# A change to a kernel

A Trainium2 kernel in raw Bass. Each change is traced through the code before it is run; then its result is given, and at the end why.

## The inputs

The reference program's inputs, by name, type and shape:

~~~text
x: float32 [2, 2048, 512]
ctx_1024: float32 [2, 77, 512]
mask_1x1xSxS2_ik0: int32 [1, 1, 2048, 77]
L0_attn_W_in: float32 [512, 2048]
L0_attn_b_in: float32 [2048]
L0_attn_W_xproj: float32 [1024, 32]
L0_attn_b_xproj: float32 [32]
L0_attn_W_dt: float32 [1024, 1024]
L0_attn_b_dt: float32 [1024]
L0_attn_W_out: float32 [1024, 512]
L0_attn_b_out: float32 [512]
L0_attn_A_log: float32 [1024, 16]
L0_attn_D_param: float32 [1024]
L0_xattn_wq_w: float32 [512, 512]
L0_xattn_wq_b: float32 [512]
L0_xattn_wk_w: float32 [512, 512]
L0_xattn_wk_b: float32 [512]
L0_xattn_wv_w: float32 [512, 512]
L0_xattn_wv_b: float32 [512]
L0_xattn_wo_w: float32 [512, 512]
L0_xattn_wo_b: float32 [512]
L0_ffn_W1: float32 [512, 2048]
L0_ffn_b1: float32 [2048]
L0_ffn_quantum_phases: float32 [2048]
L0_ffn_quantum_weights_real: float32 [2048]
L0_ffn_quantum_weights_imag: float32 [2048]
L0_ffn_W2: float32 [2048, 512]
L0_ffn_b2: float32 [512]
~~~

## The kernel

This version passes the check below. Parts that the changes do not touch are left out, as marked.

~~~python
import math
from contextlib import ExitStack
import concourse.bass as bass
from concourse import mybir
FP32 = mybir.dt.float32
FP16 = mybir.dt.float16
INT32 = mybir.dt.int32
ALU = mybir.AluOpType
ACT = mybir.ActivationFunctionType
AXIS_X = mybir.AxisListType.X
P = 128
BATCH, SEQ, D = 2, 2048, 512
TOKENS = BATCH * SEQ
KD = D // P
INNER, NSTATE = 1024, 16
NJ = INNER // P
CTX = 77
HEADS = 16
DK = D // HEADS
# ... lines 20 to 22 left out
CHUNKS = TOKENS // TC
# ... lines 24 to 26 left out
UNSCALE = 1.0 / W_SCALE
# ... lines 28 to 31 left out
TS = 512
NC = TOKENS // TS
PER_SEQ = SEQ // TS
QUADS = 4
PAIRS = NJ * 8
TOTAL = NC * PAIRS
H_GROUPS = 4
SUMS_BEHIND = 5
OUT_TILES = 16
W_OUT_AT, OUT_AT = 15, 24
def pieces_before(n):
    return n * (NJ * 3 + 1) + (2 if n else 0)
class Plan:
    def __init__(self, n):
        self.n = n
        self.base = max(n - 1, 0) * PAIRS
# ... lines 48 to 61 left out
        at, places = start, {}
        for name in self.order:
            long = name in ("dt4", "dt5", "dt6", "dt7") and 2 <= n < NC - 1 or name == "dt3" and 3 <= n < NC - 1
            count = 2 if name[0] in "uz" else 4 if long else 3
            places[name] = tuple(range(at, at + count))
            at += count
# ... lines 68 to 73 left out
class OutTile:
    def __init__(self, i):
        at = OUT_AT + i // 2 * 5 + i % 2 * 3
        self.pieces = {at + n: ks for n, ks in enumerate(((0, 4), (4, NJ)) if i % 2 else ((0, 3), (3, 6), (6, NJ)))}
        self.first, self.last = at, max(self.pieces)
OUTS = [OutTile(i) for i in range(OUT_TILES)]
def k_range(kn, places, place):
    cuts = {1: (0, kn), 2: (0, kn // 2, kn), 3: (0, 3, 6, kn), 4: (0, 2, 4, 6, kn)}[len(places)]
    i = places.index(place)
    return cuts[i], cuts[i + 1]
PLANS = [Plan(n) for n in range(NC)]
def producing(pair):
    c = pair // PAIRS
    return [(plan, pair - plan.base) for plan in PLANS[c:c + 2]]
def selective_scan_phase(nc, a):
    with ExitStack() as ctx:
        def sb(name, shape, dt=FP32):
            return ctx.enter_context(nc.sbuf_tensor(name, shape, dt))
        def ps(name, shape):
            return ctx.enter_context(nc.psum_tensor(name, shape, FP32))
        def sem(name):
            return ctx.enter_context(nc.semaphore(name))
# ... lines 96 to 100 left out
        w_xp = [sb(f"w_xp_{n}", [P, NJ, 2 * NSTATE], FP16) for n in ("high", "low")]
        b_in = sb("b_in", [P, 2 * NJ])
        b_dt = sb("b_dt", [P, NJ])
        b_xp = sb("b_xp", [2 * NSTATE, 1])
        d_skip = sb("d_skip", [P, NJ])
        decay = sb("decay", [P, NJ * NSTATE])
        carry = sb("carry", [P, NJ * NSTATE])
        zero = sb("zero", [P, 1])
        spread = sb("spread", [P, QUADS, P], FP16)
        gather = sb("gather", [P, QUADS, 32])
        spread_bc = sb("spread_bc", [2 * NSTATE, 2, P])
        x_t = sb("x_t", [P, 2, TS])
        x16 = [sb(f"x_{n}", [P, KD, TS], FP16) for n in ("high", "low")]
        u = sb("u", [P, NJ, TS])
        u16 = [sb(f"u_{n}", [P, NJ, TS], FP16) for n in ("high", "low")]
        zs = sb("zs", [P, 2, TS])
        w_xp32 = zs[:, 0, 0:NJ * 2 * NSTATE].rearrange("p (k n) -> p k n", k=NJ)
        uz = sb("uz", [P, 2, 2, TS])
        soft = sb("soft", [P, 2, TS])
        dt = sb("dt", [P, 2, TS])
        dt16 = sb("dt16", [P, 2, NJ, TS], FP16)
        dtu16 = sb("dtu16", [P, 2, NJ, TS], FP16)
# ... lines 123 to 128 stand in the diff
        y_ps = ps("y_ps", [P, TS])
        pj = ps("pj", [P, TS])
        s_w = [sem(f"a_weights_{n}_loaded") for n in range(6)]
        s_wh, s_wl = sem("a_weights_high"), sem("a_weights_low")
        s_small, s_const, s_decay = sem("a_small_loaded"), sem("a_constants"), sem("a_decay_ready")
        s_x = [sem("a_x_first_half"), sem("a_x_second_half")]
        s_xh, s_xl = sem("a_x_high"), sem("a_x_low")
        s_pj, s_ev = sem("a_projected"), sem("a_evacuated")
        s_us, s_uh, s_ul, s_uout = sem("a_u_silu"), sem("a_u_high"), sem("a_u_low"), sem("a_u_stored")
        s_zs, s_zout = sem("a_z_silu"), sem("a_z_stored")
        s_sexp, s_soft, s_dt, s_dtu = sem("a_soft_exp"), sem("a_soft_ln"), sem("a_dt_ready"), sem("a_dtu_ready")
        s_dhi, s_dlo = sem("a_dt_high"), sem("a_dt_low")
# ... lines 141 to 146 stand in the diff
        s_yout = [sem("a_y_stored_even"), sem("a_y_stored_odd")]
        s_wor, s_woh, s_wol = (sem(f"a_w_out_{n}") for n in ("loaded", "high", "low"))
        s_bcst, s_brep, s_crep = sem("a_bc_stored"), sem("a_b_replicated"), sem("a_c_replicated")
        s_yraw = [sem(f"a_y_tile_loaded_{g}") for g in range(4)]
        s_yh, s_yl, s_op, s_oe = sem("a_y_high"), sem("a_y_low"), sem("a_out_projected"), sem("a_out_evacuated")
        s_first = sem("a_first_rows_loaded")
        s_fb = sem("a_first_bias_added")
        s_ost = [sem("a_out_stored_even"), sem("a_out_stored_odd")]
# ... lines 155 to 158 left out
        stages = (h[:, 0, :, :], h[:, 1, :, :],
                  dt16[:, :, :, :].rearrange("p s j t -> p (s j t)").bitcast(FP32),
                  dtu16[:, :, :, :].rearrange("p s j t -> p (s j t)").bitcast(FP32),
                  h[:, 2, :, :], uz[:, :, :, :].rearrange("p s w t -> p (s w) t"))
        pieces = []
        for n, (name, cols) in enumerate((("w_in", slice(0, 512)), ("w_in", slice(512, 1024)),
                                          ("w_dt", slice(0, 512)), ("w_dt", slice(512, 1024)),
                                          ("w_in", slice(1024, 1536)), ("w_in", slice(1536, 2048)))):
            w, kn = (w_in, KD) if name == "w_in" else (w_dt, NJ)
            where = (slice(None), slice(None), cols)
# ... lines 169 to 178 stand in the diff
            def next_x(n, part):
                sp.wait_ge(s_xl, 2 * n + part)
                load_x(n, part, x_t)
            def store_u(n, part):
                sp.wait_ge(s_uh, 2 * n + part + 1)
                sp.dma_start(a["u_t"].rearrange("(j p) t -> p j t", p=P)[:, 4 * part:4 * part + 4, n * TS:(n + 1) * TS],
                             u[:, 4 * part:4 * part + 4, :]).then_inc(s_uout, 16)
            def store_z(n, pair):
                sp.wait_ge(s_zs, 4 * n + pair + 1)
                sp.dma_start(a["z_t"].rearrange("(j p) t -> p j t", p=P)[:, 2 * pair:2 * pair + 2, n * TS:(n + 1) * TS],
                             zs[:, :, :]).then_inc(s_zout, 16)
            def load_u(c, j):
# ... lines 191 to 194 left out
                sp.dma_start(uz[:, n % 2, 0, :], a["u_t"][j * P:(j + 1) * P, c * TS:(c + 1) * TS]).then_inc(s_ux[n % 2], 16)
            def load_z(c, j):
# ... lines 197 to 200 left out
                sp.dma_start(uz[:, n % 2, 1, :], a["z_t"][j * P:(j + 1) * P, c * TS:(c + 1) * TS]).then_inc(s_zx[n % 2], 16)
            def store_y(n):
                c, j = n // NJ, n % NJ
                sp.wait_ge(s_y, n + 1)
                sp.dma_start(a["y_t"][j * P:(j + 1) * P, c * TS:(c + 1) * TS], uz[:, n % 2, 1, :]).then_inc(s_yout[n % 2], 16)
            def replicate_bc(n):
# ... lines 207 to 209 left out
                if n >= 2:
                    sp.wait_ge(s_m1, (n - 1) * PAIRS)
                    sp.wait_ge(s_hc, (n - 1) * PAIRS)
                for w, (dst, done) in enumerate(((b_rep, s_brep), (c_rep, s_crep))):
                    for r in range(P // NSTATE):
                        sp.dma_start(dst[r * NSTATE:(r + 1) * NSTATE, n % 2, :], a["bc"][n, w * NSTATE:(w + 1) * NSTATE, :])\
                            .then_inc(done, 16)
# ... lines 217 to 223 left out
            sp.dma_start(decay[:, :], a["a_log"]).then_inc(s_small, 16)
# ... lines 225 to 243 left out
                store_y(1)
                load_u(0, 3)
                load_z(0, 3)
                store_z(0, 3)
                next_x(1, 1)
                store_y(2)
            def step(c, j):
# ... lines 251 to 256 stand in the diff
                    next_x(c + 1, 0)
                if j == 1:
                    store_z(c, 2)
                if j == 2:
                    store_z(c, 3)
                if more or j == 0:
                    store_y(c * NJ + j - 1)
                if more:
                    if j == 6:
                        replicate_bc(c + 1)
                    if j == 2:
                        next_x(c + 1, 1)
                    if j == 4:
                        store_u(c + 1, 0)
                    if j == 5:
# ... lines 272 to 277 stand in the diff
                    sp.wait_ge(s_wol, i + 1)
                else:
                    sp.wait_ge(s_yl, 2 * (i - 3))
                for r in range(2):
                    sp.dma_start(w_out_raw[:, 2 * g + r, :].rearrange("p (q t) -> p q t", q=4),
                                 a["y_t"].rearrange("(j p) t -> p j t", p=P)[:, 4 * r:4 * r + 4, i * P:(i + 1) * P])\
                        .then_inc(s_yraw[g], 16)
            def store_out_tile(i):
                sp.wait_ge(s_oe, i + 1)
                sp.dma_start(a["o"][i * P:(i + 1) * P, :], zs[:, i % 2, :]).then_inc(s_ost[i % 2], 16)
            def last_chunk(s):
                if s == OUT_AT - 2:
                    sp.wait_ge(s_pj, pieces_before(NC))
                    sp.wait_ge(s_dtu, NC * NJ)
                    sp.wait_ge(s_uout, 16 * 2 * NC)
# ... lines 293 to 296 left out
                    sp.wait_ge(s_xl, 2 * NC)
# ... lines 298 to 310 left out
            for c in range(NC):
                for j in range(4 if c == 0 else 0, NJ):
                    step(c, j)
                    if c == NC - 2 and j == 6:
                        sp.wait_ge(s_pj, PLANS[NC - 1].index("u7") + 1)
                        sp.dma_start(w_out_raw, a["w_out"].rearrange("(k p) n -> p k n", p=P)).then_inc(s_wor, 16)
                    if c == NC - 1:
# ... lines 318 to 323 left out
            store_y(NC * NJ - 1)
            for q in range(2):
                sp.wait_ge(s_yout[q], 16 * NC * NJ // 2)
        @block.tensor
        def _(pe):
            def rep_dt(pair):
                c, j, p = place(pair)
                n = c * NJ + j
# ... lines 332 to 344 stand in the diff
                    pe.wait_ge(s_dlo, c * NJ + j + 1)
                if pair >= 1:
                    pe.wait_ge(s_m1, pair)
                for s in range(2):
                    for o in range(2):
                        i = 2 * (p % 2) + o
                        last = nc.tensor.matmul(u_ps[:, o, :], spread[32 * i:32 * i + 32, p // 2, :],
                                                dtu16[32 * i:32 * i + 32, s, j, :], start=(s == 0), stop=(s == 1))
                last.then_inc(s_du, 1)
            def sums(g):
                c, j, q = g // 32, g % 32 // 4, g % 4
                if g < TOTAL // 2 - 1:
# ... lines 357 to 364 left out
                for i in range(4):
                    last = nc.tensor.matmul(y_ps[32 * i:32 * i + 32, :], gather[:, q, :], h[:, g % H_GROUPS, i, :],
# ... lines 367 to 374 left out
            def project(plan, name, w, col, x, k0, k1, kn, dst, width=P, free=None):
# ... lines 376 to 378 left out
                for k in range(k0, k1):
                    last = split_product(nc, dst, [part[:, k, col:col + width] for part in w],
# ... lines 381 to 386 left out
            def produce(plan, s):
# ... lines 388 to 402 left out
                if s in plan.bc:
                    pe.wait_ge(s_ul, 2 * n + 1 + min(plan.bc.index(s), 1))
                    project(plan, "bc", w_xp, 0, u16, *k_range(NJ, plan.bc, s), NJ, pj[0:2 * NSTATE, :], 2 * NSTATE)
            def keep_awake():
                pe.wait_ge(s_ev, pieces_before(NC))
                for k in range(6):
                    nc.tensor.matmul(pj[:, :], w_out[0][:, 0, 0:P], w_out[0][:, 0, :], start=True, stop=True)
            def out_piece(i, s):
                out = OUTS[i]
                k0, k1 = out.pieces[s]
                if s == out.first:
                    if i == 0:
                        pe.wait_ge(s_ev, pieces_before(NC))
# ... lines 416 to 421 left out
                for k in range(k0, k1):
                    tokens = slice(k % 4 * P, k % 4 * P + P)
# ... lines 424 to 434 left out
            for t in range(NJ):
                if t % 4 == 0:
                    pe.wait_ge(s_wl, 1 + t // 4)
                dst = r_ps[:, t, :] if t < 4 else u_ps[:, t - 4, :] if t < 6 else y_ps[:, :] if t == 6 else pj[:, :]
# ... lines 439 to 442 left out
            dt0_ps, bc_ps = r_ps[:, 0, :], r_ps[0:2 * NSTATE, 1, :]
            half = NJ // 2
            pe.wait_ge(s_ul, 1)
            pe.wait_ge(s_wl, 4)
            project(first, "dt0", w_dt, 0, u16, 0, half, NJ, dt0_ps, free=1)
            project(first, "bc", w_xp, 0, u16, 0, half, NJ, bc_ps, 2 * NSTATE, free=2)
            pe.wait_ge(s_ul, 2)
            project(first, "dt0", w_dt, 0, u16, half, NJ, NJ, dt0_ps)
            project(first, "bc", w_xp, 0, u16, half, NJ, NJ, bc_ps, 2 * NSTATE)
            project(first, "dt1", w_dt, P, u16, 0, half, NJ, pj[:, :], free=NJ)
# ... lines 453 to 461 stand in the diff
                if pair + 2 < TOTAL:
                    rep_dtu(pair + 2)
                for plan, s in producing(pair):
                    produce(plan, s)
                s = pair - (NC - 1) * PAIRS
                if PLANS[-1].dt[-1][-1] - PAIRS < s < OUT_AT:
                    if s == PLANS[-1].dt[-1][-1] - PAIRS + 1:
# ... lines 469 to 475 left out
                if pair + 2 < TOTAL:
                    rep_dt(pair + 2)
            sums(TOTAL // 2 - 2)
            sums(TOTAL // 2 - 1)
        @block.scalar
        def _(act):
# ... lines 482 to 488 left out
            def weights_high(n):
                act.wait_ge(s_w[n], 16)
                nc.scalar.activation(pieces[n][2], pieces[n][0], ACT.Copy, scale=W_SCALE).then_inc(s_wh, 1)
            def evacuate_u(plan, t):
# ... lines 493 to 497 left out
                nc.scalar.activation(u[:, t, :], pj[:, :], ACT.Identity, bias=b_in[:, t:t + 1], scale=UNSCALE)\
                    .then_inc(s_ev, 1)
            def silu_u(plan, t):
                tiles = slice(t - 1, t + 1)
# ... lines 502 to 504 left out
            def u_high(n, part):
                tiles = slice(4 * part, 4 * part + 4)
# ... lines 507 to 512 left out
            def evacuate_z(plan, t):
# ... lines 514 to 517 left out
                nc.scalar.activation(zs[:, t % 2, :], pj[:, :], ACT.Identity, bias=b_in[:, NJ + t:NJ + t + 1],
                                     scale=UNSCALE).then_inc(s_ev, 1)
# ... lines 520 to 523 left out
            def evacuate_bc(plan, src):
                act.wait_ge(s_pj, plan.index("bc") + 1)
                if plan.n >= 2:
                    act.wait_ge(s_bcst, 16 * (plan.n - 1))
                nc.scalar.activation(bc[:, :], src, ACT.Identity, bias=b_xp[:, 0:1], scale=UNSCALE).then_inc(s_ev, 1)
            def evacuate_b(plan, src):
                act.wait_ge(s_pj, plan.index("B") + 1)
                nc.scalar.activation(b_rep[:, 0, :], src, ACT.Copy).then_inc(s_ev, 1)
            def evacuate_c(plan, src):
                act.wait_ge(s_pj, plan.index("C") + 1)
# ... lines 534 to 539 stand in the diff
                nc.scalar.activation(dt[:, g % 2, :], src, ACT.Relu, bias=b_dt[:, t:t + 1], scale=UNSCALE)
                nc.scalar.activation(soft[:, g % 2, :], src, ACT.Abs, bias=b_dt[:, t:t + 1], scale=UNSCALE)\
                    .then_inc(s_ev, 1)
            def softplus(plan, t):
                g = plan.n * NJ + t
                act.wait_ge(s_ev, plan.index(f"dt{t}") + 1)
                nc.scalar.activation(soft[:, g % 2, :], soft[:, g % 2, :], ACT.Exp, scale=-1.0).then_inc(s_sexp, 1)
                act.wait_ge(s_sexp, g + 1)
                nc.scalar.activation(soft[:, g % 2, :], soft[:, g % 2, :], ACT.Ln, bias=1.0).then_inc(s_soft, 1)
            def dt_high(plan, t):
# ... lines 550 to 552 left out
                    act.wait_ge(s_wl, 6)
                if n:
                    act.wait_ge(s_rep, (n - 1) * PAIRS + 8 * t + 8)
                    act.wait_ge(s_du, (n - 1) * PAIRS + 8 * t + 8)
                nc.scalar.activation(dt16[:, 0, t, :], dt[:, g % 2, :], ACT.Copy)
                nc.scalar.activation(dtu16[:, 0, t, :], soft[:, g % 2, :], ACT.Copy).then_inc(s_dhi, 1)
            def exps(pair):
                c, j, p = place(pair)
# ... lines 561 to 571 stand in the diff
            def skip(n):
                act.wait_ge(s_ux[n % 2], 16 * (n // 2 + 1))
                nc.scalar.activation(uz[:, n % 2, 0, :], uz[:, n % 2, 0, :], ACT.Copy,
                                     scale=d_skip[:, n % NJ:n % NJ + 1]).then_inc(s_skip, 1)
            def before_exps(plan, s):
                for t in range(NJ):
                    if plan.n and s == plan.u[t][-1]:
                        evacuate_u(plan, t)
# ... lines 580 to 583 left out
                if plan.bc and s == plan.bc[-1]:
                    evacuate_bc(plan, pj[0:2 * NSTATE, :])
# ... lines 586 to 601 left out
            def w_out_high(q):
                if q == 0:
                    act.wait_ge(s_wor, 16)
                    act.wait_ge(s_pj, PLANS[NC - 1].index("z7") + 1)
                rows = slice(2 * q, 2 * q + 2)
                nc.scalar.activation(w_out[0][:, rows, :], w_out_raw[:, rows, :], ACT.Copy, scale=W_SCALE).then_inc(s_woh, 1)
            def y_high(i):
                g = i % 4
                if i == 0:
                    act.wait_ge(s_pj, pieces_before(NC))
# ... lines 612 to 615 left out
            def evacuate_out(i):
                act.wait_ge(s_op, i + 1)
                if i == 2:
                    act.wait_ge(s_zout, 16 * 4 * NC)
                if i >= 4:
                    act.wait_ge(s_ost[i % 2], 16 * (i // 2 - 1))
                nc.scalar.activation(zs[:, i % 2, :], pj[:, :], ACT.Copy, scale=UNSCALE).then_inc(s_oe, 1)
            first = PLANS[0]
            def evacuate_first_u(t):
                act.wait_ge(s_pj, t + 1)
                src = r_ps[:, t, :] if t < 4 else u_ps[:, t - 4, :] if t < 6 else y_ps[:, :] if t == 6 else pj[:, :]
                nc.scalar.activation(u[:, t, :], src, ACT.Silu, bias=b_in[:, t:t + 1], scale=UNSCALE).then_inc(s_ev, 1)
# ... lines 628 to 632 left out
            nc.scalar.activation(w_xp[0][:, :, :], w_xp32[:, :, :], ACT.Copy, scale=W_SCALE).then_inc(s_wh, 1)
            nc.scalar.activation(decay[:, :], decay[:, :], ACT.Exp).then_inc(s_decay, 1)
# ... lines 635 to 645 left out
            evacuate_dt(first, 0, r_ps[:, 0, :])
            softplus(first, 0)
            evacuate_bc(first, r_ps[0:2 * NSTATE, 1, :])
            dt_high(first, 0)
            evacuate_b(first, r_ps[:, 2, :])
            evacuate_c(first, r_ps[:, 3, :])
            act.wait_ge(s_decay, 2)
            exps(0)
            exps(1)
            weights_high(5)
            for pair in range(TOTAL):
                for plan, s in producing(pair):
                    before_exps(plan, s)
                s = pair - (NC - 1) * PAIRS
                for i in range(2, OUT_TILES):
                    if s == OUTS[i].last:
# ... lines 662 to 668 stand in the diff
                    after_exps(plan, q)
                if W_OUT_AT <= s < W_OUT_AT + 4:
                    w_out_high(s - W_OUT_AT)
                for i in range(OUT_TILES):
                    if s == OUTS[i].first - 2:
                        y_high(i)
        @block.vector
        def _(dve):
            def weights_low(high, stage, low, n):
                dve.wait_ge(s_wh, n + 1)
                nc.vector.scalar_tensor_tensor(low, stage, W_SCALE, high, ALU.mult, ALU.subtract).then_inc(s_wl, 1)
            def dbu(pair):
                c, j, p = place(pair)
# ... lines 682 to 685 left out
                elif pair % PAIRS == 0:
                    dve.wait_ge(s_brep, 16 * (P // NSTATE) * c)
                if g >= H_GROUPS:
                    dve.wait_ge(s_sum, g - H_GROUPS + 1)
                o = 2 * (pair % 2)
                nc.vector.tensor_tensor(h[:, g % H_GROUPS, o:o + 2, :], u_ps[:, :, :],
                                        b_rep[:, c % 2:c % 2 + 1, :].broadcast_to([P, 2, TS]), ALU.mult).then_inc(s_m1, 1)
            def scans(pair):
                c, j, p = place(pair)
# ... lines 695 to 707 stand in the diff
                nc.vector.tensor_tensor(uz[:, n % 2, 1, :], y_ps[:, :], uz[:, n % 2, 1, :], ALU.mult).then_inc(s_y, 1)
            def w_out_low(q):
                dve.wait_ge(s_woh, q + 1)
                rows = slice(2 * q, 2 * q + 2)
                nc.vector.scalar_tensor_tensor(w_out[1][:, rows, :], w_out_raw[:, rows, :], W_SCALE, w_out[0][:, rows, :],
                                               ALU.mult, ALU.subtract).then_inc(s_wol, 1)
            def x0_tile(i):
                dve.wait_ge(s_op, i + 1)
                if i == 0:
                    dve.wait_ge(s_first, 32)
                nc.vector.scalar_tensor_tensor(a["x0"][:, i, :], pj[:, :], UNSCALE, a["x0"][:, i, :], ALU.mult, ALU.add)\
# ... lines 719 to 725 left out
            nc.vector.tensor_scalar(decay[:, :], decay[:, :], -1.0, None, ALU.mult).then_inc(s_decay, 1)
# ... lines 727 to 733 left out
            nc.vector.tensor_tensor(dt[:, 0, :], dt[:, 0, :], soft[:, 0, :], ALU.add).then_inc(s_dt, 1)
            dve.wait_ge(s_dt, 1)
            nc.vector.tensor_tensor(soft[:, 0, :], dt[:, 0, :], u[:, 0, :], ALU.mult).then_inc(s_dtu, 1)
            dve.wait_ge(s_dhi, 1)
            nc.vector.tensor_tensor(dt16[:, 1, 0, :], dt[:, 0, :], dt16[:, 0, 0, :], ALU.subtract)
# ... lines 739 to 741 left out
            for pair in range(TOTAL):
                if pair + 1 < TOTAL:
# ... lines 744 to 747 left out
                s = pair - (NC - 1) * PAIRS
# ... lines 749 to 758 left out
            dve.wait_ge(s_carry, TOTAL)
            rows = h[:, (TOTAL - 1) // 2 % H_GROUPS, 2:4, :]
            nc.vector.tensor_tensor(rows, rows, c_rep[:, (NC - 1) % 2:(NC - 1) % 2 + 1, :].broadcast_to([P, 2, TS]), ALU.mult)\
                .then_inc(s_hl, 1)
            gate(NC * NJ - 1)
        @block.gpsimd
        def _(pool):
            def x_low(n, part):
                pool.wait_ge(s_xh, 2 * n + part + 1)
                ks = slice(2 * part, 2 * part + 2)
                nc.gpsimd.tensor_tensor(x16[1][:, ks, :], x_t[:, :, :], x16[0][:, ks, :], ALU.subtract).then_inc(s_xl, 1)
            def u_low(n, part, t0, t1):
                pool.wait_ge(s_uh, 2 * n + part + 1)
                tiles = slice(4 * part + t0, 4 * part + t1)
# ... lines 773 to 775 left out
            def dt_and_dtu(plan, t):
                g = plan.n * NJ + t
                pool.wait_ge(s_soft, g + 1)
                nc.gpsimd.tensor_tensor(dt[:, g % 2, :], dt[:, g % 2, :], soft[:, g % 2, :], ALU.add).then_inc(s_dt, 1)
                pool.wait_ge(s_dt, g + 1)
                pool.wait_ge(s_uh, 2 * plan.n + t // 4 + 1)
                nc.gpsimd.tensor_tensor(soft[:, g % 2, :], dt[:, g % 2, :], u[:, t, :], ALU.mult).then_inc(s_dtu, 1)
            def dt_low(plan, t):
                g = plan.n * NJ + t
                pool.wait_ge(s_dhi, g + 1)
                nc.gpsimd.tensor_tensor(dt16[:, 1, t, :], dt[:, g % 2, :], dt16[:, 0, t, :], ALU.subtract)
                nc.gpsimd.tensor_tensor(dtu16[:, 1, t, :], soft[:, g % 2, :], dtu16[:, 0, t, :], ALU.subtract)\
                    .then_inc(s_dlo, 1)
            def weigh(pair):
                c, j, p = place(pair)
                pool.wait_ge(s_carry, pair + 1)
                if pair == 0:
                    pool.wait_ge(s_ev, PLANS[0].index("C") + 1)
                elif pair % PAIRS == 0:
                    pool.wait_ge(s_crep, 16 * (P // NSTATE) * c)
                o = 2 * (pair % 2)
# ... lines 797 to 802 stand in the diff
                    if n and s == plan.x[part] + 1:
                        x_low(n, part)
                    if n and s == plan.u_high[part] + 1:
                        u_low(n, part, 0, 2)
                    if n and s == plan.u_high[part] + 2:
                        u_low(n, part, 2, 4)
                for t in range(NJ):
                    if n == 0 and t == 0:
# ... lines 811 to 821 left out
            nc.gpsimd.memset(zero[:, :], 0.0).then_inc(s_const, 1)
            nc.gpsimd.memset(spread[:, :, :], 0.0).then_inc(s_const, 1)
            x_low(0, 0)
            for i in range(4):
                pool.wait_ge(s_const, 2 + i)
                nc.gpsimd.affine_select(out=spread[:, :, :], in_=spread[:, :, :], compare_op=ALU.not_equal, fill=1.0,
                                        base=-32 * i, pattern=[[-8, QUADS], [-1, 8], [0, NSTATE]], channel_multiplier=1)\
# ... lines 829 to 831 left out
            nc.gpsimd.affine_select(out=spread_bc[:, :, :], in_=spread_bc[:, :, :], compare_op=ALU.not_equal, fill=1.0,
                                    base=0, pattern=[[-NSTATE, 2], [0, 8], [-1, NSTATE]], channel_multiplier=1)\
# ... lines 834 to 837 left out
            nc.gpsimd.affine_select(out=gather[:, :, :], in_=gather[:, :, :], compare_op=ALU.is_ge, fill=0.0,
                                    base=0, pattern=[[P, QUADS], [-NSTATE, 32]], channel_multiplier=1).then_inc(s_const, 1)
            pool.wait_ge(s_const, 10)
            nc.gpsimd.affine_select(out=gather[:, :, :], in_=gather[:, :, :], compare_op=ALU.is_ge, fill=0.0,
                                    base=NSTATE - 1, pattern=[[-P, QUADS], [NSTATE, 32]], channel_multiplier=-1)\
                .then_inc(s_const, 1)
            nc.gpsimd.memset(a["ident"][:, :], 0.0).then_inc(a["s_ident"], 1)
            pool.wait_ge(a["s_ident"], 1)
            nc.gpsimd.affine_select(out=a["ident"][:, :], in_=a["ident"][:, :], compare_op=ALU.not_equal, fill=1.0,
                                    base=0, pattern=[[-1, P]], channel_multiplier=1).then_inc(a["s_ident"], 1)
            pool.wait_ge(s_dt, 1)
            pool.wait_ge(s_dtu, 1)
            pool.wait_ge(s_dlo, 1)
# ... lines 851 to 856 stand in the diff
                for i in range(OUT_TILES):
                    for r in range(2):
                        if s == OUTS[i].first - 2 + r:
                            y_low(i, r)
                if s == OUT_AT:
                    pool.wait_ge(s_pj, pieces_before(NC))
                    nc.gpsimd.memset(a["kv_inputs"][-1], 1.0).then_inc(a["s_ones"], 1)
                if s == OUT_AT - 2:
                    pool.wait_ge(s_xl, 2 * NC)
# ... lines 866 to 873 left out
TWO_PI = 2.0 * math.pi
# ... lines 875 to 877 left out
def attention_ffn_phase(nc, a):
    with ExitStack() as ctx:
        def sb(name, shape, dt=FP32):
            return ctx.enter_context(nc.sbuf_tensor(name, shape, dt))
        def ps(name, shape):
            return ctx.enter_context(nc.psum_tensor(name, shape, FP32))
        def sem(name):
            return ctx.enter_context(nc.semaphore(name))
        ident = a["ident"]
        w_out = sb("w_out", [P, 2, NJ, D], FP16)
        w_q = sb("w_q", [P, 2, KD, D], FP16)
        w_o = sb("w_o", [P, 2, KD, D], FP16)
# ... lines 890 to 892 left out
        rows = sb("rows", [P, 3, D])
# ... lines 894 to 903 left out
        y16 = sb("y16", [P, 2, NJ, TC], FP16)
# ... lines 905 to 908 left out
        xa16 = sb("xa16", [P, 2, KD, TC], FP16)
        q_t = sb("q_t", [P, KD, TC])
        x2_16 = sb("x2_16", [P, 2, KD, TC], FP16)
# ... lines 912 to 922 left out
        act16 = sb("act16", [P, 2, NF, TC], FP16)
# ... lines 924 to 998 left out
        def _(sp):
# ... lines 1000 to 1012 left out
            def store_projection(i, src):
                sp.wait_ge(s_oe, i + 1)
                load(a["o"].rearrange("(t p) d -> p t d", p=P)[:, EARLY_OUT * NT + i:EARLY_OUT * NT + i + 1, :],
                     src.unsqueeze(1), s_ost)
# ... lines 1017 to 1023 left out
            def first():
# ... lines 1025 to 1030 left out
                for n, name in enumerate(("b_out", "b_o", "b_2")):
                    load(rows[:, n, :], a[name].broadcast_to([P, D]), s_rows)
# ... lines 1033 to 1083 left out
        def _(pe):
            mm = nc.tensor.matmul
            def transposes(src, dst, done):
# ... lines 1087 to 1089 left out
                last.then_inc(done, 1)
# ... lines 1091 to 1135 left out
            def values(batch, ks, bias):
# ... lines 1137 to 1139 left out
                if bias:
# ... lines 1141 to 1161 left out
            def scores(c, t, batch, lanes, ops):
# ... lines 1163 to 1170 left out
                for i in range(HU):
                    for lane in lanes:
                        rows_of = slice(lane * DK, (lane + 1) * DK)
# ... lines 1174 to 1298 left out
        def _(act):
            def weights_high(n):
# ... lines 1301 to 1309 left out
                nc.scalar.activation(pieces[n][2], pieces[n][0], ACT.Copy, scale=W_SCALE).then_inc(s_whi, 1)
            def deviation(n, i, count):
                act.wait_ge(s_mv[n], count)
                nc.scalar.activation(std[:, i, :], mv[:, i, :, 1], ACT.Sqrt, bias=eps[:, 0:1]).then_inc(s_sd[n], 1)
# ... lines 1314 to 1323 left out
            def queries_out(c, tiles):
                for t in tiles:
# ... lines 1326 to 1329 left out
                    nc.scalar.activation(q_t[:, t, :], sps_by_k[:, t, :], ACT.Identity, bias=b_q[:, t:t + 1],
                                         scale=UNSCALE * DK ** -0.5).then_inc(s_q, 1)
# ... lines 1332 to 1338 left out
            def out_evacuated(i, psum):
# ... lines 1340 to 1342 left out
                nc.scalar.activation(o_out[:, :] if i < OPS_FIRST * NT else out_ring[i % NT], psum[:, i % NT, :], ACT.Copy,
                                     scale=UNSCALE).then_inc(s_oe, 1)
            def ring_stored(m):
                act.wait_ge(s_ost, (m + 1) * NT * 16)
            def keys_out():
                act.wait_ge(s_kvp, 1)
                for t in range(KD):
                    last = nc.scalar.activation(k_t[:, :, t, :], keys_psum(t).rearrange("p (b n) -> p b n", b=BATCH),
                                                ACT.Identity, bias=a["b_k"][:, t:t + 1])
# ... lines 1352 to 1356 left out
            def hid_out(b, n):
                act.wait_ge(s_actl, b * NU + max(n - 2, 0))
                act.wait_ge(s_hp, b * NF + 2 * n + 2)
                for i in range(2):
                    f = 2 * n + i
                    nc.scalar.activation(arg[:, n % 3, i, :], fps[:, n % 2, i, :], ACT.Identity,
                                         bias=turns[:, f:f + 1], scale=UNSCALE * 0.1 / TWO_PI)
                for i in range(2):
                    f = 2 * n + i
                    last = nc.scalar.activation(hid[:, n % 3, i, :], fps[:, n % 2, i, :], ACT.Identity,
                                                bias=b_1[:, f:f + 1], scale=UNSCALE)
                last.then_inc(s_h, 1)
            def sine(b, n):
                act.wait_ge(s_fr, b * NU + n + 1)
                nc.scalar.activation(arg[:, n % 3, :, :], arg[:, n % 3, :, :], ACT.Sin, scale=6.283185).then_inc(s_sin, 1)
# ... lines 1372 to 1376 left out
            def exps(c, t):
                act.wait_ge(s_sma, c * NT * 2 + 2 * t + 2)
                nc.scalar.activation(pr[:, t, :, :], pr[:, t, :, :], ACT.Exp).then_inc(s_pexp, 1)
# ... lines 1380 to 1386 left out
            def values_high(c, t):
# ... lines 1388 to 1390 left out
                tokens = slice(t * P, (t + 1) * P)
                nc.scalar.activation(xa16[:, 0, :, tokens], tr_of_tile[:, t, :, :], ACT.Copy).then_inc(s_av, 1)
            def first():
# ... lines 1394 to 1422 left out
                nc.scalar.activation(tmp[:, 0:2, :], tmp[:, 0:2, :], ACT.Sin, scale=6.283185).then_inc(s_par, 1)
# ... lines 1424 to 1518 left out
        def _(dve):
# ... lines 1520 to 1524 left out
            def weights_low(n):
# ... lines 1526 to 1529 left out
                nc.vector.scalar_tensor_tensor(pieces[n][3], pieces[n][0], W_SCALE, pieces[n][2], ALU.mult, ALU.subtract)\
                    .then_inc(s_wlo, 1)
            def low_of(src, dst, high_done, count, done):
                dve.wait_ge(high_done, count)
                nc.vector.tensor_tensor(dst[:, 1, :, :], src, dst[:, 0, :, :], ALU.subtract).then_inc(done, 1)
            def residual_wo(c, par, t):
# ... lines 1536 to 1540 left out
                nc.vector.scalar_tensor_tensor(x2[:, par, t, :], sps[:, t, :], UNSCALE, x1[:, par, t, :], ALU.mult, ALU.add)\
                    .then_inc(s_rwo, 1)
            def residual_w2(d, par):
                dve.wait_ge(s_xb2, d + 1)
                for t in range(NT):
                    dve.wait_ge(s_w2, d * NT + t + 1)
                    nc.vector.scalar_tensor_tensor(x2[:, par, t, :], nat[:, t, :], UNSCALE, x2[:, par, t, :], ALU.mult, ALU.add)\
# ... lines 1548 to 1560 left out
            def normalize(n, i, c, x, into=None):
# ... lines 1562 to 1564 left out
                for t in range(NT):
                    nc.vector.tensor_scalar((x if into is None else into)[:, t, :], x[:, t, :], mv[:, i, t, 0:1], rstd[:, i, t:t + 1],
                                            ALU.subtract, ALU.mult).then_inc(s_x[n], 1)
            def fraction(b, n):
                dve.wait_ge(s_h, b * NU + n + 1)
                nc.vector.tensor_scalar(whole[:, n % 2, :, :], arg[:, n % 3, :, :], ROUND, ROUND, ALU.add, ALU.subtract)\
# ... lines 1571 to 1574 left out
            def mix(b, n):
                dve.wait_ge(s_sin, b * NU + n + 1)
                for i in range(2):
                    f = 2 * n + i
                    nc.vector.scalar_tensor_tensor(hid[:, n % 3, i, :], arg[:, n % 3, i, :], gain[:, f:f + 1],
                                                   hid[:, n % 3, i, :], ALU.mult, ALU.add).then_inc(s_mix, 1)
# ... lines 1581 to 1584 left out
            def mask(c):
                dve.wait_ge(s_mask, (c + 1) * 16)
                nc.vector.tensor_scalar(cap[:, :, :], mask_i[:, :, :], 0.0, KEPT, ALU.not_equal, ALU.mult).then_inc(s_cap, 1)
                dve.wait_ge(s_cap, c * 2 + 1)
                nc.vector.tensor_scalar(cap[:, :, :], cap[:, :, :], MASKED, None, ALU.add).then_inc(s_cap, 1)
            def masked(c, t, lanes):
                for lane in lanes:
# ... lines 1592 to 1595 left out
                    nc.vector.tensor_tensor(pr[:, t, HU * lane:HU * (lane + 1), :],
                                            sps[:, unit % 2, 0:HU * CTX].rearrange("p (h k) -> p h k", k=CTX),
                                            cap[:, t:t + 1, :].broadcast_to([P, HU, CTX]), ALU.min).then_inc(s_sc, 1)
# ... lines 1599 to 1601 left out
            def less_maximum(c, t):
                dve.wait_ge(s_sma, c * NT * 2 + 2 * t + 1)
                nc.vector.tensor_tensor(pr[:, t, :, :], pr[:, t, :, :],
                                        smax[:, t, :].unsqueeze(2).broadcast_to([P, HEADS, CTX]), ALU.subtract)\
                    .then_inc(s_sma, 1)
            def exp_sums(c, t):
                dve.wait_ge(s_pexp, c * NT + t + 1)
                nc.vector.tensor_reduce(ssum[:, t, :], pr[:, t, :, :], AXIS_X, ALU.add).then_inc(s_ss, 1)
            def probabilities(c, t):
# ... lines 1611 to 1613 left out
                nc.vector.tensor_tensor(pr[:, t, :, :], pr[:, t, :, :],
                                        sinv[:, t, :].unsqueeze(2).broadcast_to([P, HEADS, CTX]), ALU.mult).then_inc(s_pn, 1)
            def values_low(c, t):
                dve.wait_ge(s_av, c * NT + t + 1)
                tokens = slice(t * P, (t + 1) * P)
                nc.vector.tensor_tensor(xa16[:, 1, :, tokens], tr_of_tile[:, t, :, :], xa16[:, 0, :, tokens], ALU.subtract)\
                    .then_inc(s_avl, 1)
            def first():
# ... lines 1622 to 1627 left out
                nc.vector.tensor_scalar(b_q[:, :], b_q[:, :], DK ** -0.5, None, ALU.mult).then_inc(s_bq, 1)
# ... lines 1629 to 1644 left out
                link(nc.vector.tensor_scalar(tmp[:, 2, :], theta[:, :], 1.0 / TWO_PI, ROUND, ALU.mult, ALU.add))
                link(nc.vector.tensor_scalar(tmp[:, 2, :], tmp[:, 2, :], ROUND, None, ALU.subtract))
                link(nc.vector.scalar_tensor_tensor(theta[:, :], tmp[:, 2, :], -6.28125, theta[:, :], ALU.mult, ALU.add))
                link(nc.vector.scalar_tensor_tensor(theta[:, :], tmp[:, 2, :], -(TWO_PI - 6.28125), theta[:, :], ALU.mult, ALU.add))
                link(nc.vector.tensor_scalar(turns[:, :], theta[:, :], 1.0 / TWO_PI, None, ALU.mult))
                link(nc.vector.tensor_scalar(tmp[:, 0, :], turns[:, :], 0.25, None, ALU.add))
                link(nc.vector.tensor_copy(tmp[:, 1, :], turns[:, :]))
                for i in range(2):
                    link(nc.vector.tensor_scalar(tmp[:, 2, :], tmp[:, i, :], ROUND, ROUND, ALU.add, ALU.subtract))
# ... lines 1654 to 1657 left out
                link(nc.vector.scalar_tensor_tensor(turns[:, :], b_1[:, :], 0.1 / TWO_PI, turns[:, :], ALU.mult, ALU.add))
# ... lines 1659 to 1664 left out
                link(nc.vector.tensor_tensor(tmp[:, 0, :], tmp[:, 0, :], w_re[:, :], ALU.mult))
                link(nc.vector.tensor_tensor(tmp[:, 1, :], tmp[:, 1, :], w_im[:, :], ALU.mult))
                link(nc.vector.tensor_tensor(tmp[:, 0, :], tmp[:, 0, :], tmp[:, 1, :], ALU.add))
                link(nc.vector.tensor_scalar(tmp[:, 0, :], tmp[:, 0, :], 0.1, None, ALU.mult))
                nc.vector.tensor_tensor(gain[:, :], tmp[:, 0, :], w_im[:, :], ALU.mult).then_inc(s_parv, 1)
# ... lines 1670 to 1778 left out
        def _(pool):
            def row(n):
                return rows[:, n:n + 1, :].broadcast_to([P, NT, D])
            def o_bias(c):
                pool.wait_ge(s_oin, c * 16)
                nc.gpsimd.tensor_tensor(o_in[:, :, :], o_in[:, :, :], row(0), ALU.add).then_inc(s_ob, 1)
            def x1_sum(c, par):
                pool.wait_ge(s_ob, c)
                pool.wait_ge(s_xin, c * 16)
                nc.gpsimd.tensor_tensor(x1[:, par, :, :], x1[:, par, :, :], o_in[:, :, :], ALU.add).then_inc(s_x1, 1)
            def x1_bias(c, par):
                pool.wait_ge(s_x1tp, c + 1)
                nc.gpsimd.tensor_tensor(x1[:, par, :, :], x1[:, par, :, :], row(1), ALU.add).then_inc(s_xb1, 1)
            def x2_bias(b, par):
                pool.wait_ge(s_x2tp, b + 1)
                nc.gpsimd.tensor_tensor(x2[:, par, :, :], x2[:, par, :, :], row(2), ALU.add).then_inc(s_xb2, 1)
# ... lines 1795 to 1828 left out
def program(nc, a):
    with ExitStack() as ctx:
        def sb(name, shape, dt=FP32):
            return ctx.enter_context(nc.sbuf_tensor(name, shape, dt))
        region = sb("region", [P, 8 * 2 * 2048], FP16)
# ... lines 1834 to 1858 left out
def kernel(**inputs):
# ... lines 1860 to 1866 left out
    x = arr("x").reshape(TOKENS, D)
    arrays = {
# ... lines 1869 to 1875 left out
        "a_log": arr("L0_attn_A_log").reshape(NJ, 4, 4, 8, NSTATE).transpose(3, 4, 0, 2, 1).reshape(P, NJ * NSTATE), "d_param": columns(arr("L0_attn_D_param")),
# ... lines 1877 to 1881 left out
        "w_1": arr("L0_ffn_W1"), "b_1": columns(arr("L0_ffn_b1")),
        "theta": columns(arr("L0_ffn_quantum_phases")),
        "w_re": columns(arr("L0_ffn_quantum_weights_real")), "w_im": columns(arr("L0_ffn_quantum_weights_imag")),
        "w_2": arr("L0_ffn_W2"), "b_2": arr("L0_ffn_b2").reshape(1, -1),
    }
    nc = bacc.Bacc("TRN2", target_bir_lowering=False, num_devices=1)
    aps, sent = {}, {}
    for name, value in arrays.items():
# ... lines 1890 to 1895 stand in the diff
    aps["y_t"] = nc.dram_tensor("y_t_dram", (INNER, TOKENS), FP32, kind="Internal").ap()
    aps["out"] = nc.dram_tensor("result", (TOKENS, D), FP32, kind="ExternalOutput").ap()
    program(nc, aps)
    r = run_bass_kernel_spmd(nc, [sent], core_ids=[0])
    return r.results[0]["result"].reshape(BATCH, SEQ, D)
~~~

## The check

Each version is built for the chip and then run in the instruction-level simulator with its race detector on. The run must end, and the outputs must be finite and agree with the reference within bounds. A version can fail by a data race, a semaphore race, a deadlock, NaN or inf, wrong values, a read of memory that it has not written, or a refusal by the build. The simulator fills memory that was never written with NaN and refuses most reads of bytes that still belong to an earlier tile.

## Change 1, to the kernel above

~~~diff
--- before.py
+++ after.py
@@ -123,6 +123,7 @@
         bc = sb("bc", [2 * NSTATE, TS])
         b_rep = sb("b_rep", [P, 2, TS])
         c_rep = sb("c_rep", [P, 2, TS])
+        joint = sb("joint", [P, NJ, 2, 2, QUADS])
         h = sb("h", [P, H_GROUPS, 4, TS])
         r_ps = ps("r_ps", [P, 4, TS])
         u_ps = ps("u_ps", [P, 2, TS])
@@ -141,6 +142,8 @@
         s_rep, s_du = sem("a_dt_spread"), sem("a_dtu_spread")
         s_da, s_m1, s_scan, s_carry = sem("a_da_ready"), sem("a_dbu_ready"), sem("a_scanned"), sem("a_carry_saved")
         s_hl = sem("a_last_hc_ready")
+        s_joint, s_jst, s_jld = sem("a_joint_column_ready"), sem("a_joint_dt_stored"), sem("a_joint_dt_loaded")
+        s_jmul, s_jexp = sem("a_joint_dt_scaled"), sem("a_joint_decay_ready")
         s_hc, s_sum, s_y, s_skip = sem("a_hc_ready"), sem("a_summed"), sem("a_y_ready"), sem("a_skip_ready")
         s_ux = [sem("a_u_reloaded_even"), sem("a_u_reloaded_odd")]
         s_zx = [sem("a_z_reloaded_even"), sem("a_z_reloaded_odd")]
@@ -169,10 +172,27 @@
             stage = stages[n] if kn == KD else stages[n].rearrange("p (k n) -> p k n", k=kn)
             pieces.append((stage, a[name].rearrange("(k p) n -> p k n", p=P)[where], w[0][where], w[1][where]))
         x_stages = (x_t, soft)
+        no_decay = zero[:, :].bitcast(FP16)[:, 0:1]
         def place(pair):
             return pair // PAIRS, pair % PAIRS // 8, pair % 8
+        def continued(n):
+            return n % PER_SEQ != 0
+        def joints_before(n):
+            return n - (n + PER_SEQ - 1) // PER_SEQ
         @block.sync
         def _(sp):
+            def joint_dt(n, t):
+                if n >= NC or not continued(n):
+                    return
+                done = joints_before(n) * NJ + t
+                sp.wait_ge(s_dt, n * NJ + t + 1)
+                sp.dma_start(a["dt_first"][n, t, :].rearrange("(c r) -> r c", c=8),
+                             dt[:, (n * NJ + t) % 2, 0:1], allow_slow_non_contiguous=True).then_inc(s_jst, 16)
+                sp.wait_ge(s_jst, 16 * (done + 1))
+                if done >= NJ:
+                    sp.wait_ge(s_joint, (done - NJ + 1) * 8)
+                sp.dma_start(joint[:, t, :, :, :].rearrange("p h o q -> p (h o q)"), a["dt_first"][n, t, :].rearrange("(c r) -> c r", c=8).unsqueeze(1)
+                             .broadcast_to([8, NSTATE, 16])).then_inc(s_jld, 16)
             def load_x(n, part, stage):
                 sp.dma_start(stage[:, :, :], a["x_t"].rearrange("(k p) t -> p k t", p=P)
                              [:, 2 * part:2 * part + 2, n * TS:(n + 1) * TS]).then_inc(s_x[part], 16)
@@ -251,6 +271,12 @@
                 more = c + 1 < NC
                 load_u(c, j)
                 load_z(c, j)
+                if j == 7:
+                    joint_dt(c + 1, 0)
+                if j == 1:
+                    joint_dt(c, 3)
+                if j == 2 and c == 1:
+                    joint_dt(c, 4)
                 if j == 6 and more:
                     store_z(c + 1, 0)
                 if j == 0 and more:
@@ -272,6 +298,16 @@
                         store_u(c + 1, 1)
                     if j == 7:
                         store_z(c + 1, 1)
+                        joint_dt(c + 1, 1)
+                if j == 0:
+                    joint_dt(c, 2)
+                if j == 1 and c != 1:
+                    joint_dt(c, 4)
+                if j == 2:
+                    joint_dt(c, 5)
+                if j == 3:
+                    joint_dt(c, 6)
+                    joint_dt(c, 7)
             def load_y_tile(i):
                 g = i % 4
                 if i < 4:
@@ -332,13 +368,16 @@
                 if p == 0:
                     pe.wait_ge(s_dlo, n + 1)
                 if pair >= 2:
-                    pe.wait_ge(s_scan, 2 * pair - 2)
+                    pe.wait_ge(s_scan, pair - 1)
                 for s in range(2):
                     for o in range(2):
                         i = 2 * (p % 2) + o
-                        last = nc.tensor.matmul(r_ps[:, 2 * (pair % 2) + o, :], spread[32 * i:32 * i + 32, p // 2, :],
-                                                dt16[32 * i:32 * i + 32, s, j, :], start=(s == 0), stop=(s == 1))
+                        last = nc.tensor.matmul(r_ps[:, 2 * (pair % 2) + o, o:TS], spread[32 * i:32 * i + 32, p // 2, :],
+                                                dt16[32 * i:32 * i + 32, s, j, o:TS], start=(s == 0), stop=(s == 1))
                 last.then_inc(s_rep, 1)
+            def joint_decay_zero(bank):
+                rows = slice(32 * bank, 32 * bank + 32)
+                nc.tensor.matmul(r_ps[:, bank, 0:1], spread[rows, 0, :], no_decay[rows, :], start=True, stop=True)
             def rep_dtu(pair):
                 c, j, p = place(pair)
                 if p == 0:
@@ -453,9 +492,11 @@
             pe.wait_ge(s_const, 8)
             for w in range(2):
                 spread_state(first, w, r_ps[:, 2 + w, :])
+            joint_decay_zero(1)
             rep_dt(0)
             rep_dtu(0)
             pe.wait_ge(s_ev, first.index("C") + 1)
+            joint_decay_zero(3)
             rep_dt(1)
             rep_dtu(1)
             for pair in range(TOTAL):
@@ -534,6 +575,9 @@
                 nc.scalar.activation(c_rep[:, 0, :], src, ACT.Copy).then_inc(s_ev, 1)
             def evacuate_dt(plan, t, src=pj[:, :]):
                 g = plan.n * NJ + t
+                n = (g - 2) // NJ
+                if g >= 2 and continued(n):
+                    act.wait_ge(s_jst, 16 * (joints_before(n) * NJ + (g - 2) % NJ + 1))
                 act.wait_ge(s_pj, plan.index(f"dt{t}") + 1)
                 if g >= 2:
                     act.wait_ge(s_dlo, g - 1)
@@ -561,11 +605,27 @@
                 act.wait_ge(s_rep, pair + 1)
                 for o in range(2):
                     col = j * NSTATE + 2 * p + o
-                    bank = r_ps[:, 2 * (pair % 2) + o, :]
+                    bank = r_ps[:, 2 * (pair % 2) + o, o:TS]
                     nc.scalar.activation(bank, bank, ACT.Exp, scale=decay[:, col:col + 1]).then_inc(s_da, 1)
+            def joint_decay(pair):
+                c, j, p = place(pair)
+                if continued(c) and p == 0:
+                    act.wait_ge(s_jmul, joints_before(c) * NJ + j + 1)
+                    nc.scalar.activation(joint[:, j, :, 1, :], joint[:, j, :, 1, :], ACT.Exp).then_inc(s_jexp, 1)
+            def joint_column(pair):
+                c, j, p = place(pair)
+                if continued(c):
+                    if p == 0:
+                        act.wait_ge(s_jexp, joints_before(c) * NJ + j + 1)
+                    act.wait_ge(s_m1, pair + 1)
+                    act.wait_ge(s_carry, pair - PAIRS + 1)
+                    col = j * NSTATE + 2 * p + 1
+                    at = h[:, pair // 2 % H_GROUPS, 2 * (pair % 2) + 1, 0:1]
+                    nc.scalar.activation(at, joint[:, j, p % 2, 1, p // 2:p // 2 + 1], ACT.Identity, bias=at, scale=carry[:, col:col + 1])\
+                        .then_inc(s_joint, 1)
             def save_carry(pair):
                 c, j, p = place(pair)
-                act.wait_ge(s_scan, 2 * pair + 2)
+                act.wait_ge(s_scan, pair + 1)
                 o = 2 * (pair % 2)
                 nc.scalar.activation(carry[:, j * NSTATE + 2 * p:j * NSTATE + 2 * p + 2],
                                      h[:, pair // 2 % H_GROUPS, o:o + 2, TS - 1], ACT.Copy).then_inc(s_carry, 1)
@@ -662,7 +722,9 @@
                         evacuate_out(i)
                 save_carry(pair)
                 if pair + 2 < TOTAL:
+                    joint_decay(pair + 2)
                     exps(pair + 2)
+                    joint_column(pair + 2)
                 if pair % 8 == 3:
                     skip(pair // 8)
                 for plan, q in producing(pair):
@@ -695,13 +757,15 @@
                 dve.wait_ge(s_m1, pair + 1)
                 if c % PER_SEQ:
                     dve.wait_ge(s_carry, pair - PAIRS + 1)
-                for o in range(2):
-                    col = j * NSTATE + 2 * p + o
-                    dve.wait_ge(s_da, 2 * pair + o + 1)
-                    row = h[:, pair // 2 % H_GROUPS, 2 * (pair % 2) + o, :]
-                    start = carry[:, col:col + 1] if c % PER_SEQ else zero[:, 0:1]
-                    nc.vector.tensor_tensor_scan(row, r_ps[:, 2 * (pair % 2) + o, :], row, start, ALU.mult, ALU.add)\
-                        .then_inc(s_scan, 1)
+                dve.wait_ge(s_da, 2 * pair + 2)
+                if continued(c):
+                    dve.wait_ge(s_joint, joints_before(c) * PAIRS + pair % PAIRS + 1)
+                o = 2 * (pair % 2)
+                col = j * NSTATE + 2 * p
+                rows = h[:, pair // 2 % H_GROUPS, o:o + 2, :].rearrange("p o t -> p (o t)")
+                start = carry[:, col:col + 1] if continued(c) else zero[:, 0:1]
+                nc.vector.tensor_tensor_scan(rows, r_ps[:, o:o + 2, :].rearrange("p o t -> p (o t)"), rows, start,
+                                             ALU.mult, ALU.add).then_inc(s_scan, 1)
             def gate(n):
                 dve.wait_ge(s_sum, 4 * n + 4)
                 dve.wait_ge(s_zx[n % 2], 16 * (n // 2 + 1))
@@ -797,6 +861,13 @@
                 rows = h[:, pair // 2 % H_GROUPS, o:o + 2, :]
                 nc.gpsimd.tensor_tensor(rows, rows, c_rep[:, c % 2:c % 2 + 1, :].broadcast_to([P, 2, TS]), ALU.mult)\
                     .then_inc(s_hc, 1)
+            def joint_dt_scaled(pair):
+                c, j, p = place(pair)
+                if continued(c) and p == 0:
+                    done = joints_before(c) * NJ + j
+                    pool.wait_ge(s_jld, 16 * (done + 1))
+                    odd = decay[:, j * NSTATE:(j + 1) * NSTATE].rearrange("p (q h o) -> p h q o", q=QUADS, h=2)[:, :, :, 1]
+                    nc.gpsimd.tensor_tensor(joint[:, j, :, 1, :], joint[:, j, :, 1, :], odd, ALU.mult).then_inc(s_jmul, 1)
             def produce(plan, s):
                 n = plan.n
                 for part in range(2):
@@ -851,6 +922,8 @@
             for pair in range(TOTAL):
                 if pair < TOTAL - 1:
                     weigh(pair)
+                if pair + 5 < TOTAL:
+                    joint_dt_scaled(pair + 5)
                 for plan, s in producing(pair):
                     produce(plan, s)
                 s = pair - (NC - 1) * PAIRS
@@ -1890,6 +1963,7 @@
         sent[f"dram_{name}"] = np.ascontiguousarray(value)
         aps[name] = nc.dram_tensor(f"dram_{name}", value.shape, mybir.dt.from_np(value.dtype), kind="ExternalInput").ap()
     aps["bc"] = nc.dram_tensor("bc_dram", (TOKENS // 512, 2 * NSTATE, 512), FP32, kind="Internal").ap()
+    aps["dt_first"] = nc.dram_tensor("dt_first_dram", (TOKENS // 512, NJ, P), FP32, kind="Internal").ap()
     aps["u_t"] = nc.dram_tensor("u_t_dram", (INNER, TOKENS), FP32, kind="Internal").ap()
     aps["z_t"] = nc.dram_tensor("z_t_dram", (INNER, TOKENS), FP32, kind="Internal").ap()
     aps["o"] = nc.dram_tensor("o_dram", (TOKENS, D), FP32, kind="Internal").ap()
~~~

### Trace

1. Hunks in order.
- SBUF `joint` [128, 8, 2, 2, 4] FP32 is added, 512 bytes per partition.
- Five semaphores are added: `s_joint`, `s_jst`, `s_jld`, `s_jmul`, `s_jexp`.
- `no_decay`, `continued`, `joints_before` and the SP function `joint_dt` are added. `joint_dt` stores dt column 0 to `dt_first` and reloads it into `joint`.
- `step` calls `joint_dt` at j 7, 0, 1, 2 and 3.
- `rep_dt` waits `s_scan` at `pair - 1` and writes columns `o:TS`. `joint_decay_zero` writes column 0 of banks 1 and 3.
- `evacuate_dt` waits `s_jst`. `exps` works on `o:TS`.
- `joint_decay` and `joint_column` run on ACT. `save_carry` waits `pair + 1`.
- `scans` becomes one scan over 1024 elements.
- Pool gains `joint_dt_scaled`.
- DRAM `dt_first` (8, 8, 128) is added.

2. Counts. TS=512, so PER_SEQ=4, NC=8, PAIRS=64. `joints_before(1)` = 1-4//4 = 0, `joints_before(2)` = 2-5//4 = 1, `joints_before(5)` = 5-8//4 = 3, `joints_before(7)` = 7-10//4 = 5. These equal the numbers of earlier continued chunks.
The calls for chunk 1 run (1,0) and (1,1) at step (0,7), (1,2) at step (1,0), (1,3) at j=1, (1,4) and (1,5) at j=2, (1,6) and (1,7) at j=3. `done` runs 0 to 7. For chunk 2, tile 4 comes at j=1 after tile 3, so the order holds. Each store waits its own full count before the next begins, so `s_jst` never mixes two stores.

3. Does the joined scan reset at its middle? `rep_dt` writes bank 1 or 3 from column 1, and `exps` begins at column 1 for o=1. Column 0 keeps the product from `no_decay`. By the Trainium skill's PSUM page, `start` clears the written bits of the bank and not its data, so later pairs leave the zero there. The matmul is [32,128] by [32,1] in FP16, and `zero` bitcast to FP16 gives two zero halves. `pe.wait_ge(s_const, 8)` covers the memset of `zero` (1) and the making of `spread` (2 to 6).

4. Who else holds those banks? Bank 1 held `bc_ps`. `spread_state` needs the evacuated `bc`, though its wait is left out. Bank 3 held C, and `pe.wait_ge(s_ev, first.index("C") + 1)` precedes its zeroing. Row tiles: bank 1 always takes rows 32 to 63 (pair even, o=1, i=1) and bank 3 rows 96 to 127 (i=3), the same rows as in `joint_decay_zero`. No two row tiles meet in one of these banks from this addition.

5. Scan counts. Pair 2 in `rep_dt` waits `s_scan` 1, which is the scan of pair 0, the last reader of banks 0 and 1. Pair 3 waits 2. Pair 511 waits 510, the scan of pair 509. `save_carry(0)` waits 1. `s_da` at `2 * pair + 2` covers both exponentials. The operands are one PSUM tensor and one SBUF tensor, and (o t) merges adjacent rows, so the shapes are both [128, 1024].

6. The joint term for pair 64 (c=1, j=0, p=0): `joint_column(64)` is issued in ACT's trip 62. It waits `s_jexp` 1, `s_m1` 65 and `s_carry` 1. DVE issues `dbu(64)` in trip 63 ahead of `scans(63)`, and nothing printed there waits on `s_joint` for pair 64, so no cycle shows. The value is `joint * carry + at`, which is exp(A·dt0)·carry + dBu. The scan waits `s_joint` 0·64+0+1 = 1. For pair 128 it waits 65. For pair 511 it waits 5·64+63+1 = 384. These agree with one increment per continued pair.

7. Reuse of `joint`: `done`=8 waits `s_joint` (8-8+1)·8 = 8, the eight pairs that read tile 0 in the previous continued chunk. The slot of `dt` is held by `act.wait_ge(s_jst, ...)` for g-2, which is the tile that last used the slot.

8. Layout. `rep_dt` takes channels 32i + 8(p//2) + c8, with i = 2h+o and q = p//2. The channel is therefore 8·r + c8 with r = 4i+q = 8h+4o+q, which is the order of `joint`'s (h o q). `odd` splits decay column 4q+2h+o as (q h o), the same matching. The store sends partition k = 8r+c to address 16c+r, by `"(c r) -> r c"` with shape [16, 8]. Its source is [128, 1]: 128 elements each, in unlike shapes. Whether the builder accepts unlike shapes of equal count is not printed.

9. What shape does the load's source have? The line is `a["dt_first"][n, t, :].rearrange("(c r) -> c r", c=8).unsqueeze(1).broadcast_to([8, NSTATE, 16])`. With 128 elements and c=8, r=16. The rearrangement gives [c, r] = [8, 16] and `unsqueeze(1)` gives [8, 1, 16]. The target is [8, 16, 16]. Only the middle dimension has size 1. Dimension 0 is 8 against 8, and dimension 2 is 16 against 16. Neither is broadcast. The other calls of `broadcast_to` in the kernel stretch a dimension of size 1 and keep the rest equal, for example [P, 1, TS] to [P, 2, TS].

10. What would be needed there? The destination is partition 16·c8 + state with 16 values r, so the pattern is c outermost, state repeated, r contiguous: [8, 1, 16]. The stored address 16c+r fits that order. The first such call is `joint_dt(1, 0)` at step (0, 7): n=1 is continued, so the line is met while SP's program is being built.

11. If the broadcast were not checked, the steps would be 16, 0, 1 with counts 8, 16, 16. The largest offset is 7·16+15 = 127, within the 128 values of the tile.

12. Remaining places. `joint_dt_scaled` on Pool uses SBUF only, with shapes [128, 2, 4] on both sides. `joint_column` has an SBUF bias and scale of [128, 1]. `allow_slow_non_contiguous` stands on the store, and the load has no such flag, which is a second sign against this line. The SBUF total cannot be formed from the printed lines.

13. Weighing. The synchronisation and the zero column hold up as printed. The line doubted first is the load in `joint_dt`, whose [8, 1, 16] view is asked to broadcast to [8, 16, 16]. The forecast is a refusal while the program is built. Behind it, should the builder let it through, could stand a read of unwritten bytes or wrong values.

Verdict before the run: the build refuses it (chance of passing: 4 in 100).

### Result

The version failed with a semaphore race.

~~~text
SemaphoreRace: Pool (I-21858) waits for semaphore $143 a_joint_dt_loaded >= 48, which can be met by SP (I-189) (incremented it to 48) and also by SP (I-199) (incremented it to 64): on hardware the wait may pass after either.
~~~

## Trying a fix

The message concerns Pool's wait for `s_jld` >= 48, in `joint_dt_scaled` for `done` = 2: 16 * (2 + 1). SP's third load raises the count to 48 and its fourth to 64. Change 1 makes `joint_dt` wait for `s_jst`, its own store, but nothing there waits for `s_jld` before load `done` = 3 is issued. By the message, load 3's increment can then meet the count of 48 too. A repair must order each load after the full count of the one before. A wait in `joint_dt` does so for every tile with the one semaphore. `s_jst` has no such slip, because SP waits for each store. The run did not stop at the refusal forecast in step 13.

~~~diff
--- before.py
+++ after.py
@@ -190,4 +190,6 @@
                              dt[:, (n * NJ + t) % 2, 0:1], allow_slow_non_contiguous=True).then_inc(s_jst, 16)
                 sp.wait_ge(s_jst, 16 * (done + 1))
+                if done:
+                    sp.wait_ge(s_jld, 16 * done)
                 if done >= NJ:
                     sp.wait_ge(s_joint, (done - NJ + 1) * 8)
~~~

Before load `done`, exactly `done` loads have been issued, so the new wait is unambiguous, and every later increment follows those that Pool counts. The awaited load is already issued and depends on nothing later in SP's program, so no cycle is added. The remaining risk is a second fault behind this one: the load's view questioned in steps 9 to 11 could still give wrong values or an unwritten read, and left-out lines could hide a data race. Chance of passing: 77 in 100.

The patched version passed the check.

The pass confirms that ordering each load of `joint` behind the last one's full count removes the race, and the values agree with the reference; the patched version was not run on a chip. The patch cures the fault. It holds back whatever SP issues after the new wait until the previous load's full count is there, while the joined scan stays whole. The forecast's doubt about the load's view did not come true. The try's sentence that a repair must order each load after the full count of the one before is too strict. A load ordered after Pool's wait for the one before would be safe too, and so would separate semaphores for loads that can be in flight together.

## Why change 1 failed

On HWDGE the sequencer posts 16 − k at once. With an outer 8, k is at most 8, so at least 8 of each load's 16 can come with no data landed. Before the change neither the semaphore nor its loads existed.

The trace in hindsight. Step 2 checked that "`s_jst` never mixes two stores" and stopped there. No step asked the same of `s_jld`, and no step quoted Pool's `pool.wait_ge(s_jld, 16 * (done + 1))`. Setting that count beside the loads that can raise it would have shown the race.

Step 13 forecast a refusal of the `broadcast_to` line. The failing version was built and ran, and the patched version passed without an edit to that line, so the refusal is refuted. Step 12's "second sign" falls with it. Step 13's claim that the synchronisation holds up is false.

To carry over. When a change adds a series of DMAs on one semaphore, look at each intermediate wait: it is enough that every increment it does not count is ordered either after the increments it counts or after the wait itself. Loads that may be in flight together can instead have separate semaphores. In this check, waiting for a different DMA's semaphore, here the store's, did not give that order.
